# A change to a kernel

A Trainium2 kernel in raw Bass. Each change is traced through the code before it is run; then its result is given, and at the end why.

## The inputs

From the reference program:

~~~python
kernel_name = 'mk_macaron_d1_jaxref_r8_852e16'
~~~

The reference program's inputs, by name, type and shape:

~~~text
L0_attn_h: float32 [1, 2048, 256]
L0_attn_Wq: float32 [256, 256]
L0_attn_bq: float32 [256]
L0_attn_Wk: float32 [256, 256]
L0_attn_bk: float32 [256]
L0_attn_Wv: float32 [256, 256]
L0_attn_bv: float32 [256]
L0_attn_Wo: float32 [256, 256]
L0_attn_bo: float32 [256]
L0_ffn_gate_W_packed: int32 [2048, 128]
L0_ffn_gate_scales: float32 [2048, 8]
L0_ffn_up_W_packed: int32 [2048, 128]
L0_ffn_up_scales: float32 [2048, 8]
L0_ffn_down_W_packed: int32 [256, 1024]
L0_ffn_down_scales: float32 [256, 64]
~~~

## The kernel

This version passes the check below. Parts that the changes do not touch are left out, as marked.

~~~python
from contextlib import ExitStack
import concourse.bass as bass
from concourse import mybir
F32 = mybir.dt.float32
F32R = mybir.dt.float32r
BF16 = mybir.dt.bfloat16
I32 = mybir.dt.int32
U8 = mybir.dt.uint8
U16 = mybir.dt.uint16
F16 = mybir.dt.float16
ALU = mybir.AluOpType
ACT = mybir.ActivationFunctionType
AX = mybir.AxisListType
P = 128
T, H, F = 2048, 256, 2048
# ... lines 16 to 19 left out
BT = 512
NB = T // BT
SUB = BT // P
PL = 2
# ... lines 24 to 45 left out
def build_program(nc, h, Wq, bq, Wk, bk, Wv, bv, Wo, bo, gW, gS, uW, uS, dW, dS, out):
# ... lines 47 to 50 left out
    with outer:
        sb = tensors(outer, "all")
        x = sb("x", [P, TT, H], F32)
        with ExitStack() as before_wt:
            early_codes = tensors(before_wt, "decode")("early_codes", [P, 8, GT, P], I32)
        with ExitStack() as before_heads:
            wt = tensors(before_heads, "qkv")("wt", [P, 2, 3, PL, H], F32R)
            rows_v = tensors(before_heads, "qkv")("rows_v", [P, SUB, H], F32)
        heads = sb("heads", [P, TT, H], F32)
        w_hi = sb("w_hi", [P, 3 * NG, PL, GT * P], F32R)
        w_lo = sb("w_lo", [P, 3 * NG, PL, GT * P], F32R)
        w_part = (w_hi, w_lo)
        raw_o = sb("raw_o", [P, 2, H], F32)
        bias_o = sb("bias_o", [P, H], F32)
        ident = sb("ident", [P, P], F32)
        identb = sb("identb", [P, P], BF16)
        stats = sb("stats", [P, TT, 6], F32)
        mean_var = sb("mean_var", [P, TT, 2], F32)
# ... lines 69 to 74 stand in the diff
        def as_f32(ap):
            return ap.bitcast(F32)
        def norm_stats(b):
            for i in range(SUB):
                t = b * SUB + i
# ... lines 80 to 85 stand in the diff
                    last = nc.tensor.transpose(psum[:, bank + pl, i * P:(i + 1) * P],
                                               xb[:, i, pl::PL], ident[:, :])
            return last
        def front(s):
            JOBS = 3 * NG
            ACC = 6
            JOB_OF = {0: 2, 1: 3, 2: 4, 3: 5, 5: 6, 6: 7, 7: 8, 9: 9, 10: 10, 11: 11}
            LAST = NB * NQ
            NORMS = [("F", 0), ("F", 1), ("Q", 0), ("F", 2), ("Q", 1), ("F", 3), ("Q", 2), ("Q", 3)]
            F_USE = [NORMS.index(("F", b)) for b in range(NB)]
            Q_USE = [NORMS.index(("Q", b)) for b in range(NB)]
# ... lines 97 to 100 left out
            def xt_bank(use):
                return {0: 6, Q_USE[NB - 1]: 0}.get(use, 4)
# ... lines 103 to 106 left out
            groups = [(qt, p) for half in range(2) for p in range(NPAIR) for qt in (2 * half, 2 * half + 1)]
            NG_A = len(groups)
            steps = [(g, kb) for g, (qt, _) in enumerate(groups) for kb in range(0, SUB * (qt + 1), 2)]
            NS = len(steps)
            begin = [next(d for d, e in enumerate(steps) if e[0] == g) for g in range(NG_A)] + [NS]
            NL = NG_A // 2
# ... lines 113 to 129 left out
            EARLY = 4
            N_EARLY = 2 * sum(1 for g, _, _ in chunks if g < EARLY)
            def quota(d):
                return 0 if d < 8 else 3 * (d - 7) if d < 12 else 12 + (d - 11) * 84 // 36 if d < 48 else 96 + 2 * (d - 47)
            def chunk_steps():
                at = [-2] * (N_EARLY // 2)
                for i, (g, _, _) in enumerate(chunks[N_EARLY // 2:]):
                    d = next(d for d in range(NS) if quota(d) > i)
                    at.append(max(d, at[-1], free_at(g // 2) + 4))
# ... lines 139 to 145 stand in the diff
            early, early_at = [], {}
            for q in range(NQ):
                mine = []
                for k in range(EARLY_SLOTS.get(q, 0)):
                    mine.append(len(early))
                    early.append(("max", sum(1 for u in early if u[0] == "max")))
                early_at[q] = [mine[0:2], mine[2:4], mine[4:]]
                if q in EARLY_TURNS:
# ... lines 154 to 157 left out
            def turned(d):
                return [g for g in range(NG_A) if turn_at[g] == d]
            CUTS = (0, 3, 5, 8, 10)
            def maxima_behind(d, j):
                mine = [(e, hd) for e, a in enumerate(chunk_at) if a == d for hd in range(2)]
                return mine[len(mine) * CUTS[j] // 10:len(mine) * CUTS[j + 1] // 10]
            def ended(d):
                return steps[d][0] if d == NS - 1 or steps[d + 1][0] != steps[d][0] else None
            def gathered(d):
                if d == 6:
                    return 0
                return ended(d - 2) if 4 <= d < NS else None
# ... lines 170 to 180 stand in the diff
            LAST_UNITS = {(3, 1): 0, (4, 1): 1, (5, 1): 2, (5, 3): 3}
            LAST_ROWS = {(3, 3): (0, 1), (4, 3): (2, 3)}
            turn_use, gather_use = x_numbers()
            S0, M0, O0, X0 = 3, 0, 6, 7
            def max_bank(n):
                return 4 + early_use["max", n] % 2 if n < N_EARLY else M0 + n % MBANKS
            def turn_bank(g):
                return 4 + early_use["turn", g] % 2 if turn_at[g] < 0 else X0
# ... lines 189 to 192 left out
            with ExitStack() as st:
# ... lines 194 to 207 left out
                with ExitStack() as st_ffn:
# ... lines 209 to 213 left out
                    with ExitStack() as st_decode:
# ... lines 215 to 218 left out
                        turned_codes = tb("turned", [P, 2, GT * P], U16)
                        weight = tb("weight", [P, 2, PL, GT * P], F32)
                    with ExitStack() as st_raw:
                        tb = tensors(st_raw, "qkv")
                        raw = tb("raw", [P, 3, 2, H], F32)
                        wfull = tb("wfull", [P, 3, PL, H], F32)
                    tb = tensors(st_ffn, "qkv")
                    full = tb("full", [P, 2, BT], F32)
                    rest = tb("rest", [P, 2, BT], F32)
                    parts = tb("parts", [P, 2, NPART, BT], BF16)
                    bias = tb("bias", [P, 2, 2], F32)
                    bias_q = tb("bias_q", [P, 2], F32)
# ... lines 231 to 237 left out
                late_codes = k_early[:, :, :, :].rearrange("p a c t -> p (a c t)").bitcast(I32).rearrange("p (n i j) -> p n i j", i=GT, j=P)
# ... lines 239 to 250 left out
                with nc.Block() as block:
                    @block.sync
                    def _(sp):
# ... lines 254 to 266 left out
                        def load_x(b):
                            sp.dma_start(x[:, b * SUB:(b + 1) * SUB, :], h[0, b * BT:(b + 1) * BT, :].rearrange("(t p) c -> p t c", p=P)
                                         ).then_inc(s[f"x{b}"], 16)
                        def out_part(n):
                            b, u = divmod(n, NU)
                            kind, half = divmod(u, 2)
                            sp.wait_ge(s["part_3"], n + 1)
                            to = qk_dram[kind, half * 8:half * 8 + 8, :, b * BT:(b + 1) * BT].rearrange("h (d j) t -> (h d) j t", j=len(Q_PARTS))
# ... lines 275 to 301 left out
                            sp.dma_start(vals[:, k0 * SUB:(k0 + qt + 2) * SUB, 1:1 + 2 * HD], v_dram[p, :, 0:SUB * (qt + 2), :]
                                         ).then_inc(s[f"stack{b}"], 16)
                        def max_row(g):
                            sp.wait_ge(s["max_rows"], g + 1)
                            b, o = g // 2 % QSLOTS, g % 2 * BT
                            for hd in range(2):
                                sp.dma_start(queries(b)[KR:KR + NPART, hd, o:o + BT], max_rows[NPART * SUB * hd:NPART * SUB * (hd + 1), g % 2, :]
                                             ).then_inc(s[f"max_in{g % 4}"], 16)
                        def constant_rows(tile):
# ... lines 311 to 318 stand in the diff
                        for n in range(2, JOBS):
                            load_codes(n)
                        for b in range(1, NB):
                            load_x(b)
                        sp.wait_ge(s["w_lo"], JOBS)
                        for m, w in enumerate((Wq, Wk, Wv)):
                            sp.dma_start(raw[:, m, :, :], w.rearrange("(hh p) c -> p hh c", p=P)).then_inc(s["loaded"], 16)
                        for m, b_ in enumerate((bq, bk)):
                            sp.dma_start(bias[:, m, :], b_.rearrange("(hh p) -> p hh", p=P),
                                         allow_slow_non_contiguous=True).then_inc(s["loaded"], 16)
                        sp.dma_start(bias_v[:, :], bv.rearrange("(o c) -> o c", o=1).broadcast_to([P, H])).then_inc(s["loaded"], 16)
                        sp.dma_start(raw_o[:, :, :], Wo.rearrange("(hh p) c -> p hh c", p=P)).then_inc(s["loaded_o"], 16)
                        sp.dma_start(bias_o[:, :], bo.rearrange("(o c) -> o c", o=1).broadcast_to([P, H])).then_inc(s["loaded_o"], 16)
# ... lines 332 to 338 left out
                        max_row(0)
                        outs_of(2)
                        for g in range(1, EARLY):
                            max_row(g)
# ... lines 343 to 348 left out
                        sp.wait_ge(s["rest"], NU * NB - 1)
                        sp.wait_ge(s["unit"], NU * NB)
                        sp.wait_ge(s["v_sum"], SUB * NB)
                        load(2)
                        for n in (2, 3):
                            out_part(NU * (NB - 1) + n)
                        load(3)
                        outs_landed(NB - 1)
                        constant_rows(k_mid)
                        constant_rows(k_late)
                        for d in range(1, NS):
                            for g in turned(d):
                                max_row(g)
                            for n in range(4, NL):
                                if free_at(n) == d:
                                    sp.wait_ge(s["weighted"], begin[2 * before[n] + 2])
                                    load(n)
                    @block.gpsimd
                    def _(pool):
                        nc.gpsimd.memset(ident[:, :], 0.0).then_inc(s["ident"], 1)
                        pool.wait_ge(s["ident"], 1)
                        nc.gpsimd.affine_select(out=ident[:, :], in_=ident[:, :], compare_op=ALU.not_equal, fill=1.0,
                                                base=0, pattern=[[-1, P]], channel_multiplier=1).then_inc(s["ident"], 1)
                        pool.wait_ge(s["ident"], 2)
# ... lines 373 to 421 left out
                        for g in range(EARLY):
                            split_max(g)
                        def add_bias(b):
                            if b == 0:
                                pool.wait_ge(s["loaded_o"], 32)
                                pool.wait_ge(s["xb"], len(NORMS))
                            tiles = x[:, b * SUB:(b + 1) * SUB, :]
                            nc.gpsimd.tensor_tensor(tiles, tiles, bias_o[:, :].unsqueeze(1).broadcast_to([P, SUB, H]),
                                                    ALU.add).then_inc(s["biased"], 1)
                        for d in range(NS):
                            if 20 <= d < 20 + NB:
                                add_bias(d - 20)
                            for g in range(EARLY, NG_A):
                                if chunk_at[ends[g]] == d:
# ... lines 436 to 440 left out
                    def _(pe):
                        def turn_codes(n):
                            pe.wait_ge(s["byte"], n + 1)
                            if n >= 2:
                                pe.wait_ge(s["turned"], n)
# ... lines 446 to 457 left out
                        def turn(use):
                            kind, b = NORMS[use]
                            pe.wait_ge(s["xb"], use + 1)
                            if use == 1:
                                pe.wait_ge(s["weight"], JOBS)
                                pe.wait_ge(s["turned"], JOBS)
                            elif kind == "F" and b >= 2:
                                pe.wait_ge(s["full"], NU * (b - 1))
                                pe.wait_ge(s["v"], SUB * (b - 1))
                            elif (kind, b) == ("Q", 0):
                                pe.wait_ge(s["wfull"], 3)
# ... lines 469 to 473 left out
                            if use:
                                pe.wait_ge(s["xt_lo"], use)
                            turn_tensor(xb, xt_bank(use)).then_inc(s["xt_turned"], 1)
# ... lines 477 to 493 left out
                        def down(b, q):
                            pe.wait_ge(s["inner_lo"], b * NQ + q + 1)
                            if q == 0 and b:
                                pe.wait_ge(s["added"], b)
# ... lines 498 to 508 left out
                        def turn_weight(m):
                            pe.wait_ge(s["loaded"], 96)
                            pe.wait_ge(s["xt_lo"], 2)
                            if m == 2:
                                pe.wait_ge(s["wfull"], 1)
# ... lines 514 to 517 left out
                            last.then_inc(s["wt"], 1)
                        def unit(n):
                            b, u = divmod(n, NU)
                            kind, half = divmod(u, 2)
                            if u == 0:
                                pe.wait_ge(s["wt_lo"], 3)
                                pe.wait_ge(s["xt_lo"], Q_USE[b] + 1)
                            elif u < 3:
                                pe.wait_ge(s["full"], n)
# ... lines 527 to 529 left out
                            for pl in range(PL):
                                for a, c in PASSES:
                                    last = nc.tensor.matmul(psum[:, unit_bank(n), :], wt[:, a, kind, pl, half * P:(half + 1) * P],
                                                            xt[:, b % 2, c, pl, :], start=(k == 0), stop=(k == 5))
                                    k += 1
                            last.then_inc(s["unit"], 1)
                        def rows_of_v(n):
# ... lines 537 to 540 left out
                            for pl in range(PL):
                                for a, c in PASSES:
                                    last = nc.tensor.matmul(psum[:, row_bank(n), i % 2 * H:(i % 2 + 1) * H], xt[:, b % 2, a, pl, i * P:(i + 1) * P],
                                                            wt[:, c, 2, pl, :], start=(k == 0), stop=(k == 5))
                                    k += 1
                            last.then_inc(s["v_sum"], 1)
                        def project(b, part):
                            unit(NU * b + part)
# ... lines 549 to 551 left out
                        def score(d, j):
# ... lines 553 to 565 left out
                            part = slice(0, KR + NPART)
# ... lines 567 to 569 left out
                        def maxima(n):
# ... lines 571 to 577 left out
                            elif n >= N_EARLY:
                                pe.wait_ge(s["full"], NU * NB)
# ... lines 580 to 583 left out
                        def turn_max(g):
                            pe.wait_ge(s["max_parts"], g + 1)
                            if turn_use[g]:
                                pe.wait_ge(s["x_free"], turn_use[g])
                            nc.tensor.transpose(psum[0:2 * NPART * SUB, turn_bank(g), 0:HALF].bitcast(BF16),
                                                max_parts[:, g % 2].rearrange("p a b c -> p (a b c)"), identb[:, :]
                                                ).then_inc(s["x_full"], 1)
                        def early_step(u):
                            kind, n = early[u]
                            if u < 2:
                                pe.wait_ge(s["full"], NU * 2)
# ... lines 595 to 599 left out
                            if u in early_at[11][0]:
                                pe.wait_ge(s["full"], NU * 3)
# ... lines 602 to 604 left out
                            else:
                                turn_max(n)
                        def weigh(d):
# ... lines 608 to 610 left out
                            if d == 0:
                                pe.wait_ge(s["added"], NB)
# ... lines 613 to 638 left out
                        for b in range(NB):
                            pe.wait_ge(s["xt_lo"], F_USE[b] + 1)
                            for q in range(NQ):
# ... lines 642 to 661 left out
                                if b and q == 5:
                                    turn(Q_USE[b - 1])
# ... lines 664 to 673 left out
                                    down(b - 1, NQ - 2 + q)
                        down(NB - 1, NQ - 2)
                        down(NB - 1, NQ - 1)
                        pe.wait_ge(s["product"], LAST)
                        pe.wait_ge(s["max_read"], N_EARLY)
                        pe.wait_ge(s["x_free"], EARLY - 1)
                        for d in range(NS):
                            for j in range(4):
# ... lines 682 to 687 stand in the diff
                                    unit(NU * (NB - 1) + LAST_UNITS[d, j])
                                if (d, j) in LAST_ROWS:
                                    for i in LAST_ROWS[d, j]:
# ... lines 691 to 700 stand in the diff
                        gather(NG_A - 1)
                    @block.scalar
                    def _(act):
                        def take_byte(n):
                            act.wait_ge(s[f"codes{n}"], 16 if n % 3 < 2 else 32)
                            if n >= 2:
                                act.wait_ge(s["turned_c"], n - 1)
                            nc.scalar.activation(byte[:, n % 2, :], codes(n).rearrange("p a b -> p (a b)").bitcast(U8)[:, ::4],
# ... lines 709 to 725 left out
                        def take_turned(n):
# ... lines 727 to 729 left out
                            nc.scalar.activation(turned_codes[:, n % 2, :], psum[:, decode_banks(n)[0], 0:BT // 2].bitcast(BF16),
                                                 ACT.Copy).then_inc(s["turned"], 1)
                        def weight_high(n):
                            act.wait_ge(s["weight"], n + 1)
                            nc.scalar.activation(w_hi[:, n, :, :], weight[:, n % 2, :, :], ACT.Copy).then_inc(s["w_hi"], 1)
                        def root(use):
                            b = NORMS[use][1]
                            act.wait_ge(s["var"], use + 1)
                            tiles = slice(b * SUB, (b + 1) * SUB)
                            nc.scalar.activation(deviation[:, tiles], var_eps[:, tiles], ACT.Sqrt).then_inc(s["std"], 1)
                        def split(use):
                            kind, b = NORMS[use]
                            act.wait_ge(s["xt_turned"], use + 1)
                            if kind == "Q":
                                act.wait_ge(s["gu"], 2 * NQ * (b + 1))
                            elif b >= 2:
                                act.wait_ge(s["unit"], NU * (b - 1))
                                act.wait_ge(s["v_sum"], SUB * (b - 1))
                            bank = xt_bank(use)
# ... lines 749 to 759 left out
                        def take_weight(m):
                            act.wait_ge(s["wt"], m + 1)
                            nc.scalar.activation(wfull[:, m, :, :], psum[:, 4 + m % 2, :].rearrange("p (l c) -> p l c", l=PL), ACT.Copy
                                                 ).then_inc(s["wfull"], 1)
                        def take_unit(n):
                            u = n % NU
                            kind, half = divmod(u, 2)
                            act.wait_ge(s["unit"], n + 1)
                            if n >= 2:
                                act.wait_ge(s["part_3"], n - 1)
                            if n == 0:
                                act.wait_ge(s["bias_q"], 1)
                                act.wait_ge(s["wt_lo"], 3)
                            nc.scalar.activation(full[:, n % 2, :], psum[:, unit_bank(n), :], ACT.Identity,
                                                 scale=SCALE if kind == 0 else 1.0,
                                                 bias=bias_q[:, half:half + 1] if kind == 0 else bias[:, 1, half:half + 1]
                                                 ).then_inc(s["full"], 1)
                            act.wait_ge(s["full"], n + 1)
                            if n >= 2:
                                act.wait_ge(s[f"part_out{n % 2}"], 48 * (n // 2))
                            nc.scalar.activation(parts[:, n % 2, 0, :], full[:, n % 2, :], ACT.Copy).then_inc(s["part_1"], 1)
                        def second_part(n):
                            act.wait_ge(s["rest"], n + 1)
                            nc.scalar.activation(parts[:, n % 2, 1, :], rest[:, n % 2, :], ACT.Copy).then_inc(s["part_2"], 1)
# ... lines 784 to 793 left out
                        def copy_max(g):
                            act.wait_ge(s["x_full"], turn_use[g] + 1)
                            if g >= 2:
                                act.wait_ge(s[f"max_in{(g - 2) % 4}"], 32 * ((g - 2) // 4 + 1))
                            nc.scalar.activation(max_rows[:, g % 2, :], psum[0:2 * NPART * SUB, turn_bank(g), 0:HALF].bitcast(BF16), ACT.Copy
                                                 ).then_inc(s["x_free"], 1)
                            act.wait_ge(s["x_free"], turn_use[g] + 1)
                            act.sem_inc(s["max_rows"], 1)
                        for n in range(2):
                            take_byte(n)
# ... lines 804 to 812 stand in the diff
                            for q in range(NQ):
                                k = b * NQ + q
                                n = JOB_OF.get(q) if b == 0 else None
                                if n is not None:
                                    take_turned(n)
                                if b == 0 and q - 1 in JOB_OF:
                                    weight_high(JOB_OF[q - 1])
                                if k:
                                    high_part(k - 1)
# ... lines 822 to 825 left out
                                if b == 0 and q == 12:
                                    root(F_USE[1])
                                if b == 0 and q == 14:
                                    split(F_USE[1])
                                if b == 1 and q == 0:
                                    act.wait_ge(s["loaded"], 96)
                                    nc.scalar.activation(bias_q[:, :], bias[:, 0, :], ACT.Copy, scale=SCALE).then_inc(s["bias_q"], 1)
# ... lines 833 to 836 left out
                                if b and q == 3:
                                    root(Q_USE[b - 1])
                                    if b < NB - 1:
                                        root(F_USE[b + 1])
                                if b and q == 5:
                                    split(Q_USE[b - 1])
# ... lines 843 to 846 left out
                                if b == NB - 1 and q in EARLY_TURNS:
                                    copy_max(EARLY_TURNS[q])
                        high_part(LAST - 1)
                        for d, (g, kb) in enumerate(steps):
                            if d >= 2:
                                act.wait_ge(s["weighted"], d - 1)
                            for j in range(4):
                                at = first_query(groups[g][0], kb + j // 2)
                                n = 4 * d + j
# ... lines 856 to 871 stand in the diff
                    @block.vector
                    def _(dve):
                        def decode(n):
                            code, m, sg = turned_codes[:, n % 2, :], mag[:, n % 2], sign[:, n % 2]
                            dve.wait_ge(s["turned"], n + 1)
                            nc.vector.tensor_scalar(m[:, 0, :], code, 0x07, 9, ALU.bitwise_and, ALU.logical_shift_left)
                            nc.vector.tensor_scalar(sg[:, 0, :], code, 0x08, 12, ALU.bitwise_and, ALU.logical_shift_left)
                            nc.vector.tensor_scalar(m[:, 1, :], code, 0x70, 5, ALU.bitwise_and, ALU.logical_shift_left)
                            nc.vector.tensor_scalar(sg[:, 1, :], code, 0x80, 8, ALU.bitwise_and, ALU.logical_shift_left).then_inc(s["step"], 1)
                            dve.wait_ge(s["step"], n + 1)
                            nc.vector.tensor_tensor(m, m, sg, ALU.bitwise_or).then_inc(s["value"], 1)
                        def scale_weight(n):
# ... lines 884 to 887 left out
                            nc.vector.scalar_tensor_tensor(weight[:, n % 2], mag[:, n % 2].bitcast(F16), 2.0 ** 14,
                                                           psum[:, decode_banks(n)[1], :].unsqueeze(1).broadcast_to([P, PL, BT]),
                                                           ALU.mult, ALU.mult).then_inc(s["weight"], 1)
                        def weight_low(n):
                            dve.wait_ge(s["w_hi"], n + 1)
                            nc.vector.tensor_tensor(w_lo[:, n], weight[:, n % 2], as_f32(w_hi[:, n]), ALU.subtract).then_inc(s["w_lo"], 1)
                        def variance(use):
                            kind, b = NORMS[use]
                            if kind == "F":
                                dve.wait_ge(s[f"x{b}"], 16)
                            else:
                                dve.wait_ge(s["added"], b + 1)
                            norm_stats(b).then_inc(s["stats"], 1)
                            dve.wait_ge(s["stats"], use + 1)
                            for t in range(b * SUB, (b + 1) * SUB):
                                last = nc.vector.bn_aggr(mean_var[:, t, :], stats[:, t, :])
                            last.then_inc(s["aggr"], 1)
                            dve.wait_ge(s["aggr"], use + 1)
                            tiles = slice(b * SUB, (b + 1) * SUB)
                            nc.vector.tensor_scalar(var_eps[:, tiles], mean_var[:, tiles, 1], EPS, None, ALU.add).then_inc(s["var"], 1)
# ... lines 908 to 915 stand in the diff
                            for i in range(SUB):
                                t = b * SUB + i
                                last = nc.vector.tensor_scalar(xb[:, i, :], x[:, t, :], mean_var[:, t:t + 1, 0], rstd[:, t:t + 1],
                                                               ALU.subtract, ALU.mult)
                            last.then_inc(s["xb"], 1)
                        def split(use):
                            b, bank = NORMS[use][1], xt_bank(use)
                            dve.wait_ge(s["xt_hi"], use + 1)
# ... lines 924 to 929 left out
                        def product(k):
                            dve.wait_ge(s["gelu"], k + 1)
                            nc.vector.tensor_tensor(act_out[:, k % 2, :], act_out[:, k % 2, :], psum[:, 2 + k % 2, :],
                                                    ALU.mult).then_inc(s["product"], 1)
                        def add(b):
                            dve.wait_ge(s["down"], (b + 1) * NQ)
                            for j in range(2):
                                dst = x[:, b * SUB + 2 * j:b * SUB + 2 * j + 2, :].rearrange("p a c -> p (a c)")
                                last = nc.vector.scalar_tensor_tensor(dst, psum[:, ACC + j, :], 0.5, dst, ALU.mult, ALU.add)
                            last.then_inc(s["added"], 1)
                        def split_weight(m):
                            dve.wait_ge(s["wfull"], m + 1)
                            nc.vector.tensor_copy(wt[:, 0, m, :, :], wfull[:, m, :, :]).then_inc(s["wt_hi"], 1)
                            dve.wait_ge(s["wt_hi"], m + 1)
                            nc.vector.tensor_tensor(wt[:, 1, m, :, :], wfull[:, m, :, :], as_f32(wt[:, 0, m, :, :]),
                                                    ALU.subtract).then_inc(s["wt_lo"], 1)
                        def take_rows(n):
                            b, i = divmod(n, SUB)
                            dve.wait_ge(s["v_sum"], n // 2 * 2 + 2)
                            if b:
                                dve.wait_ge(s[f"v_out{i}"], 16 * b)
                            nc.vector.tensor_tensor(rows_v[:, i, :], psum[:, row_bank(n), i % 2 * H:(i % 2 + 1) * H], bias_v[:, :],
                                                    ALU.add).then_inc(s["v"], 1)
                        def first_rest(n):
                            dve.wait_ge(s["part_1"], n + 1)
                            nc.vector.tensor_tensor(rest[:, n % 2, :], full[:, n % 2, :], parts[:, n % 2, 0, :], ALU.subtract).then_inc(s["rest"], 1)
                        def third_part(n):
                            dve.wait_ge(s["part_2"], n + 1)
                            nc.vector.tensor_tensor(parts[:, n % 2, 2, :], rest[:, n % 2, :], parts[:, n % 2, 1, :],
                                                    ALU.subtract).then_inc(s["part_3"], 1)
# ... lines 960 to 967 left out
                        def maxima(n):
# ... lines 969 to 981 left out
                            else:
                                cols = P * (i + 1)
                                nc.vector.tensor_tensor_reduce(out=junk[:, hd, 0:cols], in0=psum[:, bank, 0:cols],
                                                               in1=mask[:, BT - cols:BT], scale=1.0, scalar=START,
                                                               op0=ALU.add, op1=ALU.max, accum_out=to).then_inc(s["max_read"], 1)
                            if e == ends[g] and hd == 1:
# ... lines 988 to 992 left out
                        def normalise(g):
# ... lines 994 to 997 left out
                            else:
                                dve.wait_ge(s["unit"], NU * NB)
# ... lines 1000 to 1002 left out
                            nc.vector.reciprocal(rden[:, :, :], got[:, :, 2 * HD:]).then_inc(s["rden"], 1)
                            dve.wait_ge(s["rden"], g + 1)
                            nc.vector.tensor_tensor(heads[:, qt * SUB:(qt + 1) * SUB, p * 2 * HD:(p + 1) * 2 * HD].rearrange(
                                                        "p i (a c) -> p i a c", c=HD),
                                                    got[:, :, 0:2 * HD].rearrange("p i (a c) -> p i a c", c=HD),
                                                    rden[:, :, :].unsqueeze(3).broadcast_to([P, SUB, 2, HD]),
                                                    ALU.mult).then_inc(s["x_free"], 1)
                        variance(0)
                        decode(0)
# ... lines 1012 to 1020 stand in the diff
                                k = b * NQ + q
                                n = JOB_OF.get(q) if b == 0 else None
                                if n is not None:
                                    decode(n)
                                if b == 0 and q - 1 in JOB_OF:
                                    weight_low(JOB_OF[q - 1])
                                if b == NB - 1:
                                    for u in early_at[q][0]:
# ... lines 1029 to 1044 left out
                                if b and q == 2:
                                    add(b - 1)
                                    variance(Q_USE[b - 1])
                                if 0 < b < NB - 1 and q == 3:
                                    variance(F_USE[b + 1])
                                if b and q == 4:
                                    norm(Q_USE[b - 1])
                                if b and q == 6:
                                    split(Q_USE[b - 1])
# ... lines 1054 to 1065 left out
                        add(NB - 1)
                        variance(Q_USE[NB - 1])
                        norm(Q_USE[NB - 1])
                        for d in range(NS):
                            if d == 1:
                                split(Q_USE[NB - 1])
# ... lines 1072 to 1088 left out
                        normalise(NG_A - 1)
        def back(s):
# ... lines 1091 to 1094 left out
            with ExitStack() as st:
# ... lines 1096 to 1103 left out
                with nc.Block() as block:
                    @block.sync
                    def _(sp):
                        for b in range(NB):
                            for j in range(2):
                                sp.wait_ge(s["added"], 2 * b + j + 1)
# ... lines 1110 to 1114 left out
                    def _(pe):
                        def turn_weight():
# ... lines 1117 to 1119 left out
                            last.then_inc(s["wt"], 1)
# ... lines 1121 to 1128 left out
                        def project(b):
                            pe.wait_ge(s["ot_lo"], b + 1)
                            if b == 0:
                                pe.wait_ge(s["wt_lo"], 1)
# ... lines 1133 to 1168 left out
                        def down(b, q):
                            pe.wait_ge(s["inner_lo"], b * NQ + q + 1)
                            if q == 0:
                                if b:
                                    pe.wait_ge(s["added"], 2 * b)
# ... lines 1174 to 1208 left out
                    def _(act):
# ... lines 1210 to 1214 left out
                        def root(b):
                            act.wait_ge(s["var"], b + 1)
                            tiles = slice(b * SUB, (b + 1) * SUB)
                            nc.scalar.activation(deviation[:, tiles], var_eps[:, tiles], ACT.Sqrt).then_inc(s["std"], 1)
# ... lines 1219 to 1233 left out
                        act.wait_ge(s["wt"], 1)
                        nc.scalar.activation(wt_o[:, 0, :, :], psum[:, 3, :].rearrange("p (l c) -> p l c", l=PL), ACT.Copy).then_inc(s["wt_hi"], 1)
                        for b in range(3):
                            split_heads(b)
                        root(0)
                        split_heads(3)
                        split(0)
                        for b in range(NB):
                            for q in range(NQ):
# ... lines 1243 to 1246 left out
                                if b < NB - 1 and q == 6:
                                    root(b + 1)
# ... lines 1249 to 1252 left out
                    def _(dve):
# ... lines 1254 to 1257 left out
                        def join(b):
                            for j in range(2):
                                dve.wait_ge(s["summed"], 2 * b + j + 1)
                                dst = x[:, b * SUB + 2 * j:b * SUB + 2 * j + 2, :].rearrange("p a c -> p (a c)")
                                nc.vector.tensor_tensor(dst, psum[:, SUM_BANKS[b][j], :], dst, ALU.add).then_inc(s["joined"], 1)
                        def variance(b):
# ... lines 1264 to 1270 left out
                            tiles = slice(b * SUB, (b + 1) * SUB)
                            nc.vector.tensor_scalar(var_eps[:, tiles], mean_var[:, tiles, 1], EPS, None, ALU.add).then_inc(s["var"], 1)
                        def norm(b):
                            tiles = slice(b * SUB, (b + 1) * SUB)
                            dve.wait_ge(s["std"], b + 1)
                            nc.vector.reciprocal(rstd[:, tiles], deviation[:, tiles]).then_inc(s["rstd"], 1)
                            dve.wait_ge(s["rstd"], b + 1)
                            if b:
                                dve.wait_ge(s["xt_turned"], b)
                            for i in range(SUB):
                                t = b * SUB + i
                                last = nc.vector.tensor_scalar(xb[:, i, :], x[:, t, :], mean_var[:, t:t + 1, 0], rstd[:, t:t + 1],
                                                               ALU.subtract, ALU.mult)
# ... lines 1284 to 1292 left out
                        def product(k):
                            dve.wait_ge(s["gelu"], k + 1)
                            nc.vector.tensor_tensor(act_out[:, k % 2, :], act_out[:, k % 2, :], psum[:, 2 + k % 2, :],
                                                    ALU.mult).then_inc(s["product"], 1)
                        def add(b):
                            for j in range(2):
                                dve.wait_ge(s["down"], 2 * (b + 1) * NQ - 1 + j)
                                dst = x[:, b * SUB + 2 * j:b * SUB + 2 * j + 2, :].rearrange("p a c -> p (a c)")
                                nc.vector.scalar_tensor_tensor(dst, psum[:, ACC + j, :], 0.5, dst, ALU.mult, ALU.add).then_inc(s["added"], 1)
                        dve.wait_ge(s["wt_hi"], 1)
                        nc.vector.tensor_tensor(wt_o[:, 1, :, :], psum[:, 3, :].rearrange("p (l c) -> p l c", l=PL), as_f32(wt_o[:, 0, :, :]),
                                                ALU.subtract).then_inc(s["wt_lo"], 1)
# ... lines 1305 to 1313 left out
                        for b in range(NB):
                            for q in range(NQ):
# ... lines 1316 to 1318 left out
                                if b and q == 2:
                                    add(b - 1)
# ... lines 1321 to 1323 left out
                                    variance(b + 1)
                                if b < NB - 1 and q == 7:
                                    norm(b + 1)
                                if b < NB - 1 and q == 10:
                                    split(b + 1)
                                product(k)
                        low_part(LAST - 1)
                        add(NB - 1)
        NORM = "aggr var std rstd xb "
# ... lines 1333 to 1339 stand in the diff
        B_SEMS = ("o_turned wt wt_hi wt_lo ot_hi ot_lo summed joined stats xt_turned gu product inner_lo down added xt_hi xt_lo gelu "
                  "inner_hi stored ")
        def named(phase, names):
            return {n: outer.enter_context(nc.semaphore(f"{phase}_{n}")) for n in names.split()}
        front(named("front", W_SEMS + F1_SEMS + Q_SEMS + A_SEMS + CODE_SEMS))
        back(named("back", NORM + B_SEMS))
_INS = ["L0_attn_h", "L0_attn_Wq", "L0_attn_bq", "L0_attn_Wk", "L0_attn_bk", "L0_attn_Wv", "L0_attn_bv", "L0_attn_Wo",
        "L0_attn_bo", "L0_ffn_gate_W_packed", "L0_ffn_gate_scales", "L0_ffn_up_W_packed", "L0_ffn_up_scales",
# ... lines 1348 to 1363 left out
~~~

## The check

Each version is built for the chip and then run in the instruction-level simulator with its race detector on. The run must end, and the outputs must be finite and agree with the reference within bounds. A version can fail by a data race, a semaphore race, a deadlock, NaN or inf, wrong values, a read of memory that it has not written, or a refusal by the build. The simulator fills memory that was never written with NaN and refuses most reads of bytes that still belong to an earlier tile.

## Change 1, to the kernel above

~~~diff
--- before.py
+++ after.py
@@ -69,6 +69,7 @@
         var_eps = sb("var_eps", [P, TT], F32)
         deviation = sb("deviation", [P, TT], F32)
         rstd = sb("rstd", [P, TT], F32)
+        newton = sb("newton", [P, 3, SUB], F32)
         psum = outer.enter_context(nc.psum_tensor("psum", [P, 8, BT], F32))
         qk_dram = nc.dram_tensor("qk_rows", (2, NH, KR, T), BF16, kind="Internal").ap()
         v_dram = nc.dram_tensor("v_rows", (NPAIR, P, NKB, 2 * HD), F32, kind="Internal").ap()
@@ -80,6 +81,26 @@
                 last = nc.vector.bn_stats(stats[:, bass.ds(t, 1), :].rearrange("p o c -> p (o c)"),
                                           x[:, bass.ds(t, 1), :].rearrange("p o c -> p (o c)"))
             return last
+        ROOT_OPS = 11
+        MAGIC = float(0x5F3759DF)
+        def inverse_root(dve, s, use, b):
+            tiles = slice(b * SUB, (b + 1) * SUB)
+            v, y, half, t = var_eps[:, tiles], newton[:, 0, :], newton[:, 1, :], newton[:, 2, :]
+            n = ROOT_OPS * use
+            nc.vector.tensor_scalar(t.bitcast(I32), v.bitcast(I32), 1, None, ALU.logical_shift_right).then_inc(s["newton"], 1)
+            nc.vector.tensor_scalar(half, v, -0.5, None, ALU.mult).then_inc(s["newton"], 1)
+            dve.wait_ge(s["newton"], n + 2)
+            nc.vector.tensor_scalar(y.bitcast(I32), t.bitcast(I32), -1.0, MAGIC, ALU.mult, ALU.add).then_inc(s["newton"], 1)
+            for step in range(3):
+                dve.wait_ge(s["newton"], n + 3 * step + 3)
+                nc.vector.tensor_tensor(t, y, half, ALU.mult).then_inc(s["newton"], 1)
+                dve.wait_ge(s["newton"], n + 3 * step + 4)
+                nc.vector.tensor_tensor(t, t, y, ALU.mult).then_inc(s["newton"], 1)
+                dve.wait_ge(s["newton"], n + 3 * step + 5)
+                if step < 2:
+                    nc.vector.scalar_tensor_tensor(y, t, 1.5, y, ALU.add, ALU.mult).then_inc(s["newton"], 1)
+                else:
+                    nc.vector.scalar_tensor_tensor(rstd[:, tiles], t, 1.5, y, ALU.add, ALU.mult).then_inc(s["rstd"], 1)
         def turn_tensor(xb, bank):
             for pl in range(PL):
                 for i in range(SUB):
@@ -139,7 +160,7 @@
                 return at
             chunk_at = chunk_steps()
             ends = [max(e for e, c in enumerate(chunks) if c[0] == g) for g in range(NG_A)]
-            turn_at = [-2, -2, -2, 0] + [chunk_at[ends[g]] + 2 for g in range(EARLY, NG_A)]
+            turn_at = [-2, -2, -2, 1] + [chunk_at[ends[g]] + 2 for g in range(EARLY, NG_A)]
             assert all(turn_at[g] < begin[g] for g in range(1, NG_A))
             EARLY_SLOTS = {1: 6, 2: 6, 3: 6, 4: 6, 11: 5, 12: 5, 13: 5, 14: 5, 15: 4}
             EARLY_TURNS = {4: 0, 12: 1, 13: 2}
@@ -170,11 +191,11 @@
             def x_numbers():
                 n, turns, gathers = 0, {}, {}
                 for d in range(-2, NS):
+                    for g in turned(d):
+                        turns[g] = n
+                        n += 1
                     if gathered(d) is not None:
                         gathers[gathered(d)] = n
-                        n += 1
-                    for g in turned(d):
-                        turns[g] = n
                         n += 1
                 gathers[NG_A - 1] = n
                 return turns, gathers
@@ -311,8 +332,8 @@
                             sp.dma_start(tile[KR:KR + NPART, :, :, :].rearrange("p a k t -> p (a k) t"),
                                          minus[KR:KR + NPART, :].unsqueeze(1).broadcast_to([NPART, 2 * SUB, BT])).then_inc(s["ones"], 16)
                         load_scales(0)
+                        load_x(0)
                         load_codes(0)
-                        load_x(0)
                         load_scales(1)
                         load_codes(1)
                         sp.dma_start(d_scales[:, :, :], dS.rearrange("(hh p) b -> p hh b", p=P)).then_inc(s["scales2"], 16)
@@ -682,6 +703,11 @@
                                 score(d, j)
                                 for e, hd in maxima_behind(d, j):
                                     maxima(2 * e + hd)
+                                if j == 0:
+                                    for g in turned(d):
+                                        if g == EARLY - 1:
+                                            pe.wait_ge(s["added"], NB)
+                                        turn_max(g)
                                 if (d, j) == (1, 2):
                                     turn(Q_USE[NB - 1])
                                 if (d, j) in LAST_UNITS:
@@ -691,10 +717,6 @@
                                         rows_of_v(SUB * (NB - 1) + i)
                                 if j == 2 and gathered(d) is not None:
                                     gather(gathered(d))
-                            for g in turned(d):
-                                if g == EARLY - 1:
-                                    pe.wait_ge(s["added"], NB)
-                                turn_max(g)
                             if d >= 1:
                                 weigh(d - 1)
                         weigh(NS - 1)
@@ -804,9 +826,9 @@
                             widen(n)
                             take_turned(n)
                         root(0)
+                        weight_high(0)
                         split(0)
-                        for n in range(2):
-                            weight_high(n)
+                        weight_high(1)
                         take_byte(2)
                         widen(2)
                         for b in range(NB):
@@ -856,16 +878,15 @@
                                 act.wait_ge(s["scored"], n + 1)
                                 nc.scalar.activation(prob[:, n % PRING, at:BT], psum[:, S0 + n % SBANKS, at:BT],
                                                      ACT.Exp).then_inc(s["exp"], 1)
+                                if j == 0:
+                                    for t in turned(d):
+                                        copy_max(t)
                                 if (d, j) == (1, 1):
                                     split(Q_USE[NB - 1])
                                 if (d, j) in ((4, 0), (5, 0), (6, 0), (6, 2)):
                                     second_part(NU * (NB - 1) + {4: 0, 5: 1, 6: 2}[d] + j // 2)
                                 if (d, j) in ((3, 2), (4, 2), (5, 2), (6, 0)):
                                     take_unit(NU * (NB - 1) + d - 3)
-                            for t in turned(d):
-                                copy_max(t)
-                            if d == 0:
-                                root(Q_USE[NB - 1])
                             if d >= 1 and ended(d - 1) is not None:
                                 copy_out(ended(d - 1))
                         copy_out(NG_A - 1)
@@ -908,8 +929,12 @@
                         def norm(use):
                             b = NORMS[use][1]
                             tiles = slice(b * SUB, (b + 1) * SUB)
-                            dve.wait_ge(s["std"], use + 1)
-                            nc.vector.reciprocal(rstd[:, tiles], deviation[:, tiles]).then_inc(s["rstd"], 1)
+                            if use == Q_USE[NB - 1]:
+                                dve.wait_ge(s["var"], use + 1)
+                                inverse_root(dve, s, 0, b)
+                            else:
+                                dve.wait_ge(s["std"], use + 1)
+                                nc.vector.reciprocal(rstd[:, tiles], deviation[:, tiles]).then_inc(s["rstd"], 1)
                             dve.wait_ge(s["rstd"], use + 1)
                             if use:
                                 dve.wait_ge(s["xt_turned"], use)
@@ -1012,9 +1037,9 @@
                         norm(0)
                         scale_weight(0)
                         decode(1)
+                        weight_low(0)
                         split(0)
                         scale_weight(1)
-                        weight_low(0)
                         weight_low(1)
                         for b in range(NB):
                             for q in range(NQ):
@@ -1333,7 +1358,7 @@
         W_SEMS = "ident turned_s wide turned_c byte turned weight w_hi w_lo step value scales0 scales1 scales2 "
         CODE_SEMS = " ".join(f"codes{n}" for n in range(3 * NG))
         F1_SEMS = NORM + "stats xt_turned gu product inner_lo down added xt_hi xt_lo gelu inner_hi x0 x1 x2 x3 "
-        Q_SEMS = ("loaded loaded_o wt wfull wt_hi wt_lo unit v_sum v bias_q full part_1 part_2 part_3 rest "
+        Q_SEMS = ("newton loaded loaded_o wt wfull wt_hi wt_lo unit v_sum v bias_q full part_1 part_2 part_3 rest "
                   "part_out0 part_out1 v_out0 v_out1 v_out2 v_out3 ")
         A_SEMS = ("stack0 stack1 stack2 stack3 max_in0 max_in1 max_in2 max_in3 made ones scored exp masked weighted "
                   "biased o_copied max_scored max_read x_full x_free row_max max_step max_parts max_rows rden ")
~~~

### Trace

1. The hunks, in order.
- A new SBUF tensor `newton` [P,3,SUB] F32, 48 bytes per partition.
- A new `inverse_root`: touches `var_eps`, `newton`, `rstd`, and semaphores `newton` and `rstd`.
- `turn_at[3]` goes from 0 to 1; every reader of `turned(d)` is touched.
- `x_numbers` counts turns before gathers within a step.
- SP issues `load_x(0)` before `load_codes(0)`.
- PE and ACT: `turn_max` and `copy_max` move to j == 0 of the step; bank X0 = 7, semaphores `x_full`, `x_free`, `max_rows`.
- ACT: `weight_high(0)` moves ahead of `split(0)`; `root(Q_USE[NB - 1])` goes.
- DVE: `norm` takes the new path for the last use; `weight_low(0)` moves before `split(0)`.
- `Q_SEMS` gains `newton`.

2. Counts in `inverse_root`, called with use 0, so n = 0. The shift and the -0.5 product bring `newton` to 2; the wait is for 2. The y write gives 3. Trip 0 waits 3, gives 4, waits 4, gives 5, waits 5, gives 6. Trip 1 waits 6, 7, 8 and ends at 9. Trip 2 waits 9, 10, 11, then increments `rstd`. Seven earlier norms gave `rstd` 7, so `dve.wait_ge(s["rstd"], use + 1)` asks for 8. Each read or overwrite of t and y has a wait on the preceding op. The counts agree.

3. Is the arithmetic right? t holds bits(v) >> 1, a raw-bit shift. Then -t + 0x5F3759DF is computed in fp32 on converted integers, per the Trainium skill's VectorE page, with rounding of about 64 in 1.6e9, which is harmless for a seed. Each trip computes y(1.5 - 0.5·v·y²); three trips reach fp32 accuracy. All operands are SBUF tensors, 4 bytes wide. No scratch is read before it is written.

4. Who supplies `var_eps`? `variance(Q_USE[NB - 1])` runs just before, and `dve.wait_ge(s["var"], use + 1)` closes the read. The remaining roots are F0, F1, Q0, F2, Q1, F3, Q2: seven, in NORMS order, which serve uses 0 to 6. No printed wait in the front needs `std` 8. The wait on `var` 8 left ACT too, but ACT's later `split` waits `xt_turned` 8, which follows `xb` 8, so nothing printed loses an order.

5. Could the start deadlock? ACT: `take_turned(0)`, `take_turned(1)`, `root(0)`, `weight_high(0)`, `split(0)`. DVE: `norm(0)`, `scale_weight(0)`, `decode(1)`, `weight_low(0)`, `split(0)`. `weight_high(0)` needs `weight` 1, from `scale_weight(0)`, which comes after `norm(0)`, which needs `root(0)`, already issued. `weight_low(0)` needs `w_hi` 1, issued before ACT's split. `weight` slot 0 and slot 1 stay separate. No cycle among these lines. The SP swap uses separate semaphores `x0` and `codes0`.

6. The bank-7 numbering. `turned(-2)` gives groups 0, 1, 2 the numbers 0, 1, 2; d = 1 gives group 3 the number 3; d = 6 gathers group 0. Within a step the turn is at j = 0 and the gather at j = 2, in line with the new count. `turn_max(3)` waits `x_free` 3 and `added` NB, which frees ACC bank 7. `turn(Q_USE[3])` at (1,2) uses banks 0 and 1, and scores use S0 = 3 upward. The place of `normalise` in DVE's step lies in unprinted lines 1072 to 1088, so the wait of a turn on the previous step's gather cannot be followed fully.

7. Who else reads `turned(d)`? SP does, and the diff leaves it alone. It has
`for g in range(1, EARLY): max_row(g)` with EARLY = 4, so `max_row(3)` is issued there. Later comes
`for d in range(1, NS): for g in turned(d): max_row(g)`.
With `turn_at[3]` = 0 this loop, starting at 1, skipped group 3. With `turn_at[3]` = 1, `turned(1)` contains 3. Is there a guard? The loop is printed whole and has none. So `max_row(3)` is issued twice.

8. Follow the second issue. `sp.wait_ge(s["max_rows"], 4)` already holds. Slot b = 3 // 2 = 1 (if QSLOTS exceeds 1), o = 3 % 2 * 512 = 512. Two DMAs read `max_rows[..., 1, :]` and write `queries(1)[KR:KR + NPART, hd, 512:1024]`, adding 32 more to `max_in3`.

9. When does it run? SP has first waited `rest` 15 and `unit` 16. The last units are issued on PE at d = 3 to 5 and taken by ACT up to (6,0). Then come load(2), two `out_part`, load(3), `outs_landed` and the constant rows. The steps per group are 2, 4, 2, 4, so group 3 is scored at d = 8 to 11. Its score reads these query rows. The first copy already brought `max_in3` to 32, so nothing that PE can wait for as group 3's copy covers the second one. The write is unordered with PE's reads of the same rows.

10. The source side. `copy_max(5)` writes `max_rows[:, 1, :]` after `max_in3` ≥ 32*((3)//4+1) = 32, met by the first two DMAs. It does not wait on `max_in3` for the second pair. The assert puts `turn_at[5]` below begin[5] = 14, close by. Later, `copy_max(9)` waits `max_in3` ≥ 64 for group 7, and that is already met by the duplicate 32. A wait on group 7's rows at 64 would likewise pass too soon; the score's waits are in unprinted lines 553 to 565.

11. Could the first `max_row(3)` hang instead? It waits `max_rows` 4, now given by ACT at d = 1, j = 0. Scores of d = 0 ran before that in the old order too, so their loads precede it on SP; `weigh(0)` follows in both versions. What SP does in lines 343 to 348 is not shown. No printed line closes a cycle.

12. Weighing. The Newton path, its counts and the start-up reorder hold. The duplicated `max_row(3)` is certain from printed lines. It rewrites query rows with no order against PE's score, and it rereads `max_rows` and inflates `max_in3`. The inflated semaphore could also be reported as a semaphore race, since the two pairs of DMAs are not ordered by a wait on `max_in3`, and wrong values could follow from group 7 on. The expected first report is the race on the memory itself.

Verdict before the run: it fails with a data race (chance of passing: 5 in 100).

### Result

The version failed with a data race.

~~~text
RaceCondition: Single-core race (core 0)
WRITE(attn_q_early) without proper synchronization with prior op READ(attn_q_early) which is PE instruction #2035, but this WRITE is only synchronized with PE instructions through #1999. The current op is SDMA packets on HWDGE queue of SP (qSPDynamicHW) engines 0,1,2 (#118 on engine 0).
Prior Instruction I-3737 :  PE Matmult wait:S[front_exp]>=34 out=[dt.float32@psum_set+1536:[[4096, 128], [1, 512]]] in=[dt.bfloat16@attn_q_early_set+2560:[[4096, 99], [1, 512]], dt.bfloat16@attn_k_early_set+1280:[[4096, 99], [1, 128]]] start_tensor_calc=True stop_tensor_calc=True tile_size=(128, 128) tile_position=(0, 0)  update:S[front_scored]++1
Current Instruction I-224 :  SP DMACopy wait:S[front_max_rows]>=4 out=[dt.bfloat16@attn_q_early_set+395776:[[4096, 3], [128, 4], [1, 128]]] in=[dt.bfloat16@attn_max_rows_set+128:[[256, 12], [1, 1], [1, 128]]] queue=qSPDynamicHW mode=Copy oob_is_err=True cce_op=AluOpType.bypass single_packet=False ant_dge_precooked=False  update:S[front_max_in3]+=16
~~~

## Trying a fix

Step 7 found it, with steps 8 and 9. The message's WRITE, waiting `front_max_rows>=4` and adding 16 to `front_max_in3`, is the repeated `max_row(3)`; PE #2035 reads `attn_q_early`. A guard on `EARLY` in SP's later loop issues it once and keeps that loop's `load(n)` calls.

~~~diff
--- before.py
+++ after.py
@@ -380,5 +380,6 @@
                         for d in range(1, NS):
                             for g in turned(d):
-                                max_row(g)
+                                if g >= EARLY:
+                                    max_row(g)
                             for n in range(4, NL):
                                 if free_at(n) == d:
~~~

SP again issues each group's `max_row` once, so `max_in3` receives 32 per group and no late write reaches the early query rows. Groups from 4 on turn at d = 8 or later and keep their DMAs. No count or space is added. The remaining risk is a fault the first one hid: the bank 7 numbering against the unprinted vector lines, or the new Newton path in the simulator's integer conversion. Chance of passing: 85 in 100.

The patched version passed the check.

The pass confirms that the repeated copy was the fault reported; removing it alone cleared the message. It does not test the Newton path or the new turn order alone, and the patched version was not run on a chip. The patch cures the fault and gives up nothing of the change. Ending SP's earlier loop before group 3 would be another place, but its copy would then come later; that was not tried.

## Why change 1 failed

The deciding rule, from the message and the code, is that a write must be ordered after earlier reads of the same bytes. Before the change, the start of `for d in range(1, NS)` protected these lines: group 3 stood in `turned(0)`, which that loop never visits.

A chip lacks the order too. While slot 1 still holds group 3 the copy rewrites equal bytes. Actual corruption was not run.

The trace in hindsight. Steps 7 and 8 decided it, and step 9 placed PE's reads at d = 8 to 11. Recounted, these hold: group starts 0, 2, 6, 8, 12, 14; `copy_max(5)` waits 32 and `copy_max(9)` waits 64 on `max_in3`; the `newton` count ends at 11.

Step 10's second fault, the inflated `max_in3`, is absent from the patched version, since the duplicate is gone. Step 6 left `normalise` open behind unprinted lines, and step 10 left the score's waits open; the patched version's pass supports the Newton path, the new turn order and the start-up reorder together, in the simulator only.

To carry over. When a schedule constant such as `turn_at[3]` moves, rerun every loop that filters on it, in every engine, and check that a lower bound such as `range(1, NS)` was not what kept an item already issued elsewhere from being issued twice.
